# A change to a kernel

A Trainium2 kernel in raw Bass. Each change is traced through the code before it is run; then its result is given, and at the end why.

## The inputs

From the reference program:

~~~python
kernel_name = 'mk_adaln_d2_jaxref_r8_4b4669'
~~~

The reference program's inputs, by name, type and shape:

~~~text
L0_attn_x: float32 [16, 256, 128]
L0_attn_w_q: float32 [128, 1024]
L0_attn_w_kv: float32 [128, 1024]
L0_attn_w_o: float32 [1024, 128]
L0_attn_k_weights: float32 [1, 16, 1, 64]
L0_ffn_norm_weight: float32 [128]
L0_ffn_router_w: float32 [8, 128]
L0_ffn_router_b: float32 [8]
L0_ffn_fc1_w: float32 [8, 512, 128]
L0_ffn_fc1_b: float32 [8, 512]
L0_ffn_fc2_w: float32 [8, 128, 512]
L0_ffn_fc2_b: float32 [8, 128]
L0_c: float32 [16, 128]
L0_wmod: float32 [128, 768]
L1_attn_Wq: float32 [8, 16, 128, 64]
L1_attn_bq: float32 [8, 16, 64]
L1_attn_Wk: float32 [8, 16, 128, 64]
L1_attn_bk: float32 [8, 16, 64]
L1_attn_Wv: float32 [8, 16, 128, 64]
L1_attn_bv: float32 [8, 16, 64]
L1_attn_Wo: float32 [8, 1024, 128]
L1_attn_bo: float32 [8, 128]
L1_attn_ln1_s: float32 [8, 128]
L1_attn_ln1_b: float32 [8, 128]
L1_attn_W1: float32 [8, 128, 512]
L1_attn_b1: float32 [8, 512]
L1_attn_W2: float32 [8, 512, 128]
L1_attn_b2: float32 [8, 128]
L1_attn_ln2_s: float32 [8, 128]
L1_attn_ln2_b: float32 [8, 128]
L1_ffn_Wg: float32 [128, 8]
L1_ffn_We: float32 [8, 128, 128]
L1_ffn_be: float32 [8, 128]
L1_c: float32 [16, 128]
L1_wmod: float32 [128, 768]
~~~

## The kernel

This version passes the check below. Parts that the changes do not touch are left out, as marked.

~~~python
from contextlib import ExitStack
import numpy as np
import concourse.bass as bass
from concourse import mybir
F32 = mybir.dt.float32
F32R = mybir.dt.float32r
BF16 = mybir.dt.bfloat16
I32 = mybir.dt.int32
U32 = mybir.dt.uint32
ALU = mybir.AluOpType
ACT = mybir.ActivationFunctionType
AX = mybir.AxisListType
P = 128
BATCH, SEQ, D = 16, 256, 128
TOKENS = BATCH * SEQ
TILES = TOKENS // P
HEADS, VAL = 16, 64
CH = HEADS * VAL
NC = CH // P
LAYERS = 8
# ... lines 21 to 23 left out
CAP = TOKENS // EXPERTS
MASKED = -1.0e6
MOD_EPS = 1e-5
SA, CA, GA, SB, CB, GB = range(6)
# ... lines 28 to 50 left out
def setup_phase(nc, sem, d, g):
    with ExitStack() as ctx:
        sb = lambda n, s, t=F32: ctx.enter_context(nc.sbuf_tensor(n, s, t))
# ... lines 54 to 77 left out
        def _(pool):
# ... lines 79 to 85 left out
            pool.affine_select(out=g["mask"][:], in_=g["mask"][:], compare_op=ALU.is_ge, fill=MASKED,
                               base=0, pattern=[[-1, P]], channel_multiplier=1).then_inc(made, 1)
            pool.wait_ge(made, 2)
            pool.tensor_copy(g["ident_b"][:], g["ident"][:]).then_inc(made, 1)
            pool.wait_ge(made, 3)
        @block.scalar
        def _(act):
            act.wait_ge(small_in, 48)
            act.activation(cond_e[:], cond[:], ACT.Exp, scale=-1.0).then_inc(exp_done, 1)
            act.wait_ge(exp_done, 1)
        @block.vector
        def _(dve):
# ... lines 98 to 100 left out
            dve.reciprocal(cond_e[:], cond_s[:]).then_inc(silu, 1)
            dve.wait_ge(silu, 2)
            dve.tensor_tensor(cond_s[:], cond[:], cond_e[:], ALU.mult).then_inc(silu, 1)
            dve.tensor_scalar(g["kw"][:], g["kw"][:], 1.0, float(D) ** -0.5, ALU.add, ALU.mult).then_inc(kw_step, 1)
# ... lines 105 to 107 left out
            mod = g["mod"]
            dve.tensor_copy(mod[:], mod_ps[:]).then_inc(mod_step, 1)
            dve.wait_ge(mod_step, 1)
            scales, gates = mod[:, :, CA:CB + 1:3, :], mod[:, :, GA:GB + 1:3, :]
            dve.tensor_scalar(scales, scales, 1.0, None, ALU.add).then_inc(mod_step, 1)
            dve.tensor_scalar(sign[:], gates, 0.0, 2.0, ALU.is_ge, ALU.mult).then_inc(mod_step, 1)
            dve.scalar_tensor_tensor(size[:], gates, -1.0, gates, ALU.mult, ALU.max).then_inc(mod_step, 1)
# ... lines 115 to 117 left out
            dve.scalar_tensor_tensor(gates, size[:], 0.25, sign[:], ALU.max, ALU.mult).then_inc(mod_step, 1)
# ... lines 119 to 121 left out
        def _(pe):
            pe.wait_ge(made, 1)
            pe.wait_ge(silu, 3)
            for k in range(2):
                pe.transpose(ct_ps[:, k, :], cond_s[:, k, :], g["ident"][0:BATCH, 0:BATCH]).then_inc(ct_filled, 1)
            pe.wait_ge(ct_copied, 1)
            pe.wait_ge(wmod_in, 32)
            for k in range(2):
                for j in range(6):
                    last = pe.matmul(mod_ps[:, k, j, :], wmod[:, k, j * D:(j + 1) * D], cond_t[:, k, :],
                                     start=True, stop=True)
            last.then_inc(mod_filled, 1)
def causal_attention_phase(nc, sem, d, g):
    with ExitStack() as ctx:
# ... lines 136 to 141 stand in the diff
        w_o = sb("a_w_o", [P, NC, D])
        stats = sb("a_stats", [P, QT, 6])
        moments = sb("a_moments", [P, QT, 2])
        carrier = sb("a_carrier", [P, 1])
        var_eps = sb("a_var_eps", [P, QT, 1])
# ... lines 147 to 179 stand in the diff
            sp.dma_start(w_raw[:, 0, :], d["w_q"]).then_inc(w_in, 16)
            sp.dma_start(w_raw[:, 1, :], d["w_kv"]).then_inc(w_in, 16)
            sp.dma_start(w_o[:], d["w_o"]).then_inc(w_in, 16)
# ... lines 183 to 189 stand in the diff
                pool.wait_ge(c["rstd_step"], b + 2)
                pool.tensor_tensor(rstd[:], var_eps[:], g["neghalf"][:, 0:QT].unsqueeze(2), ALU.pow).then_inc(c["rstd_ready"], 1)
        @block.scalar
        def _(act):
# ... lines 194 to 480 stand in the diff
        ps = lambda n, s: ctx.enter_context(nc.psum_tensor(n, s, F32))
        GT = 4
        TURNS = TILES // GT
        router_w = sb("r_w", [P, EXPERTS])
        router_b = sb("r_b", [P, EXPERTS])
        stats = sb("r_stats", [P, TILES, 6])
        moments = sb("r_moments", [P, TILES, 2])
        var_eps = sb("r_var_eps", [P, TILES])
        rstd = sb("r_rstd", [P, TILES])
        xn = sb("r_xn", [P, 2, GT, D])
        h_t = sb("r_h_t", [P, 2, GT * P])
        square = sb("r_square", [P, GT, D])
# ... lines 493 to 497 left out
        turned_x = [ps(f"r_turned_x{i}", [P, GT * P]) for i in range(2)]
        turned_h = [ps(f"r_turned_h{i}", [P, GT, D]) for i in range(2)]
        logits_ps = ps("r_logits_ps", [P, GT, EXPERTS])
        w_in, b_in, w_ready, bn_done, stats_ready, var_ready, rstd_ready = (
            sem("r_" + n) for n in "w_in b_in w_ready bn_done stats_ready var_ready rstd_ready".split())
        names = "xn_ready x_turned h_ready logits_filled h_turned squared ms_ready rms_ready hn_ready scaled_ready logits_ready".split()
# ... lines 504 to 507 left out
        def _(sp):
            start_counters(sp, [*c.values(), *hn_stored])
            sp.dma_start(router_w[:], d["router_w"]).then_inc(w_in, 16)
            sp.dma_start(g["norm_w"][:], d["norm_w"]).then_inc(w_in, 16)
            sp.dma_start(router_b[:], d["router_b"].partition_broadcast(P)).then_inc(b_in, 16)
            with sp.Fori(0, TURNS // 2) as m:
                for s in range(2):
                    n = 2 * m + s
                    sp.wait_ge(c["hn_ready"], GT * n + GT + 1)
                    sp.dma_start(g["tokens_dram"][bass.ds(n * GT * P, GT * P), :].rearrange("(t p) d -> p t d", p=P), hn[:, s, :, :])\
# ... lines 518 to 521 left out
        def _(pool):
            tile_rstd(pool, g, moments, var_eps, rstd, stats_ready, var_ready, rstd_ready)
            with pool.Fori(0, TURNS) as n:
# ... lines 525 to 530 left out
        def _(act):
            def modulate(n, s):
                act.wait_ge(c["x_turned"], n + 2)
                for k in range(2):
                    cols = slice(k * SEQ, (k + 1) * SEQ)
                    act.activation(h_t[:, s, cols], turned_x[s][:, cols], ACT.Identity, bias=g["mod"][:, 0, SB, bass.ds(2 * n + k, 1)],
                                   scale=g["mod"][:, 0, CB, bass.ds(2 * n + k, 1)]).then_inc(c["h_ready"], 1)
            def turn(n, s, more):
# ... lines 539 to 544 left out
                for i in range(GT):
                    act.activation(square[:, i, :], turned_h[s][:, i, :], ACT.Square, scale=float(D) ** -0.5,
                                   accum_out=mean_sq[:, i, :]).then_inc(c["squared"], 1)
# ... lines 548 to 550 left out
        def _(dve):
# ... lines 552 to 554 left out
            def normalise(n, s):
                for i in range(GT):
                    dve.tensor_scalar(xn[:, s, i, :], g["x"][:, bass.ds(n * GT + i, 1), :], moments[:, bass.ds(n * GT + i, 1), 0:1],
                                      rstd[:, bass.ds(n * GT + i, 1)], ALU.subtract, ALU.mult).then_inc(c["xn_ready"], 1)
            def turn(n, s, more):
# ... lines 560 to 576 left out
        def _(pe):
            def turn_x(n, s):
                pe.wait_ge(c["xn_ready"], GT * n + GT + 1)
                for i in range(GT):
                    last = pe.transpose(turned_x[s][:, i * P:(i + 1) * P], xn[:, s, i, :], g["ident"][:])
                last.then_inc(c["x_turned"], 1)
            def turn(n, s, more):
# ... lines 584 to 598 left out
def select_phase(nc, sem, d, g):
    with ExitStack() as ctx:
        sb = lambda n, s, t=F32: ctx.enter_context(nc.sbuf_tensor(n, s, t))
        ps = lambda n, s: ctx.enter_context(nc.psum_tensor(n, s, F32))
        ET = [P, EXPERTS, TILES]
        QB = CAP // P
        VALS = 5
# ... lines 606 to 609 left out
        ones = sb("s_ones", [P, P], BF16)
        before = sb("s_before", [P, P], BF16)
# ... lines 612 to 632 left out
        values = sb("s_values", [P, EXPERTS * TILES, QB, VALS], BF16)
# ... lines 634 to 645 left out
        step, prefixed, hot_ready, slotted, split_step = (sem("s_" + n) for n in "step prefixed hot_ready slotted split_step".split())
# ... lines 647 to 802 left out
def experts_phase(nc, sem, d, g):
    with ExitStack() as ctx:
        sb = lambda n, s, t=F32: ctx.enter_context(nc.sbuf_tensor(n, s, t))
        ps = lambda n, s: ctx.enter_context(nc.psum_tensor(n, s, F32))
        QB = CAP // P
        zeros = sb("e_zeros", [P, 8, D])
        bias = sb("e_bias", [LAYERS, 2 * CH])
# ... lines 810 to 825 left out
        turned = [ps(f"e_turned{i}", [P, CAP]) for i in range(2)]
# ... lines 827 to 924 left out
        def _(pe):
# ... lines 926 to 934 left out
            for e in range(EXPERTS + 1):
                if e < EXPERTS:
# ... lines 937 to 941 left out
                    for j in range(NF):
                        if e:
                            pe.wait_ge(c["h_ready"], NF * (e - 1) + j + 1)
                        cols = slice(j * P, (j + 1) * P)
# ... lines 946 to 959 left out
def combine_phase(nc, sem, d, g):
    with ExitStack() as ctx:
        sb = lambda n, s, t=F32: ctx.enter_context(nc.sbuf_tensor(n, s, t))
# ... lines 963 to 966 left out
        ones = sb("c_ones", [P, P])
        gate = [ctx.enter_context(nc.psum_tensor(f"c_gate{i}", [P, 4, D], F32)) for i in range(QX)]
        loaded = [sem(f"c_loaded{q}") for q in range(QX)]
        ones_made, diag_ready, gate_filled, term_ready, x_added = (
            sem("c_" + n) for n in "ones_made diag_ready gate_filled term_ready x_added".split())
# ... lines 972 to 1004 left out
        sb = lambda n, s, t=F32: ctx.enter_context(nc.sbuf_tensor(n, s, t))
        ps = lambda n, s: ctx.enter_context(nc.psum_tensor(n, s, F32))
# ... lines 1007 to 1009 left out
        moments = sb("n_moments", [P, TILES, 2])
        var_eps = sb("n_var_eps", [P, TILES])
        rstd = sb("n_rstd", [P, TILES])
        xn = sb("n_xn", [P, 2, GT, D])
        turned_x = [ps(f"n_turned_x{i}", [P, GT * P]) for i in range(2)]
        xn_ready, x_turned, state_t_ready = (sem("n_" + n) for n in "xn_ready x_turned state_t_ready".split())
        bn_done, stats_ready, var_ready, rstd_ready = (
            sem("n_" + n) for n in "bn_done stats_ready var_ready rstd_ready".split())
# ... lines 1018 to 1052 left out
def stack_phase(nc, sem, d, g):
    UNIT = 4 * P
    UNITS = LAYERS * (TOKENS // UNIT)
# ... lines 1056 to 1058 left out
        sb = lambda n, s, t=F32: ctx.enter_context(nc.sbuf_tensor(n, s, t))
        ps = lambda n, s: ctx.enter_context(nc.psum_tensor(n, s, F32))
# ... lines 1061 to 1065 left out
        w_hi = sb("t_w_hi", [P, 3, CH], F32R)
        w_lo = sb("t_w_lo", [P, 3, CH], F32R)
# ... lines 1068 to 1101 left out
        moments = sb("t_moments", [P, 2, 4, 2])
        var_eps = sb("t_var_eps", [P, 2, 4, 1])
        rstd = sb("t_rstd", [P, 2, 4, 1])
# ... lines 1105 to 1122 left out
        def run(eng, step):
            for t in range(4):
                step(t, t)
            with eng.Fori(0, LAYERS - 1) as layer:
                for i in range(4, 12):
                    step(layer * PER + i, 4 + i, closing=layer + 1 if i == 7 else None, opening=layer + 1 if i == 8 else None)
            for t in range(UNITS - 4, UNITS + 4):
                step(t, t)
# ... lines 1131 to 1180 left out
            def three_pass(out, kind, chunk, s, first):
                cols = slice(chunk * P, (chunk + 1) * P)
                pe.matmul(out, w_hi[:, kind, cols], x_hi[:, s, :], start=first, stop=False, skip_group_check=True)
                pe.matmul(out, w_hi[:, kind, cols], x_lo[:, s, :], start=False, stop=False, skip_group_check=True)
                return pe.matmul(out, w_lo[:, kind, cols], x_hi[:, s, :], start=False, stop=True, skip_group_check=True)
# ... lines 1186 to 1193 left out
            def values(t, s, q, half):
                pe.wait_ge(c["v_drained"], 8 * t + 2 * q + half + 1)
                three_pass(v_ps[:], 2, 2 * q + half, s, True).then_inc(c["v_filled"], 1)
# ... lines 1197 to 1426 left out
            def values(t, s, q, k):
                if k == 0:
                    dve.wait_ge(c["k_ready"], 4 * t + q + 2)
                dve.wait_ge(c["v_filled"], 8 * t + 2 * q + k + 2)
                for n in range(2):
                    last = dve.tensor_tensor_reduce(junk[:, n, :], v_ps[:, n * SEQ:(n + 1) * SEQ],
                                                    feat_k[:, q % 2, k * UNIT + n * SEQ:k * UNIT + (n + 1) * SEQ], 1.0, 0.0,
                                                    ALU.mult, ALU.add, sum_kv[:, s, n, 2 * q + k:2 * q + k + 1])
                last.then_inc(c["v_drained"], 1)
# ... lines 1436 to 1472 left out
            def normalise(u, j, bank, out, rstd_ready, ready):
                dve.wait_ge(rstd_ready, u + 2)
                for i in range(4):
                    dve.tensor_scalar(out[:, i * P:(i + 1) * P], bank[:, i * P:(i + 1) * P], moments[:, j, i, 0:1], rstd[:, j, i, :],
                                      ALU.subtract, ALU.mult).then_inc(ready, 1)
# ... lines 1478 to 1621 left out
        turned = [ctx.enter_context(nc.psum_tensor(f"x_turned{i}", [P, GT, D], F32)) for i in range(2)]
        gated_ready, turned_back, x_added = (sem("x_" + n) for n in "gated_ready turned_back x_added".split())
# ... lines 1624 to 1649 left out
def top2_phase(nc, sem, d, g):
    with ExitStack() as ctx:
        sb = lambda n, s, t=F32: ctx.enter_context(nc.sbuf_tensor(n, s, t))
        ps = lambda n, s: ctx.enter_context(nc.psum_tensor(n, s, F32))
        GT = 4
        TURNS = TILES // GT
        ROW = [P, GT, EXPERTS]
        w_gate = sb("m_w_gate", [P, EXPERTS])
        w_raw = sb("m_w_raw", [P, EXPERTS * D])
        w_hi = sb("m_w_hi", [P, EXPERTS * D], F32R)
        w_lo = sb("m_w_lo", [P, EXPERTS * D], F32R)
        w_bias = sb("m_w_bias", [GT * EXPERTS, GT, D])
        order = sb("m_order", [P, EXPERTS])
        ones = sb("m_ones", [P, P])
# ... lines 1664 to 1666 left out
        moments = sb("m_moments", [P, TILES, 2])
        var_eps = sb("m_var_eps", [P, TILES])
        rstd = sb("m_rstd", [P, TILES])
        xn = sb("m_xn", [P, GT, D])
        h = sb("m_h", [P, GT * P])
        h_hi = sb("m_h_hi", [P, 2, GT * P], F32R)
        h_lo = sb("m_h_lo", [P, 2, GT * P], F32R)
# ... lines 1674 to 1679 left out
        first = sb("m_first", ROW)
# ... lines 1681 to 1687 left out
        bias = sb("m_bias", [P, 2, GT, D])
# ... lines 1689 to 1694 left out
        w_in, b_in, b_zeroed, w_hi_ready, w_split, made, diag_ready, gate_filled, gate_copied, bn_done, stats_ready, var_ready, rstd_ready = (
            sem("m_" + n) for n in "w_in b_in b_zeroed w_hi_ready w_split made diag_ready gate_filled gate_copied bn_done stats_ready "
                                   "var_ready rstd_ready".split())
# ... lines 1698 to 1705 left out
            sp.sem_inc(c["x_added"], 1)
# ... lines 1707 to 1734 left out
                    pool.tensor_tensor(x, x, gated[:], ALU.add).then_inc(c["x_added"], 1)
# ... lines 1736 to 1745 left out
            def modulate(n, s):
                act.wait_ge(c["h_filled"], n + 2)
                for k in range(2):
                    cols = slice(k * SEQ, (k + 1) * SEQ)
                    act.activation(h[:, cols], h_ps[:, cols], ACT.Identity, bias=g["mod"][:, 1, SB, bass.ds(2 * n + k, 1)],
                                   scale=g["mod"][:, 1, CB, bass.ds(2 * n + k, 1)]).then_inc(c["h_ready"], 1)
                act.wait_ge(c["h_ready"], 2 * n + 3)
                act.activation(h_hi[:, s, :], h[:], ACT.Copy).then_inc(c["h_hi_ready"], 1)
# ... lines 1754 to 1770 left out
            def normalise(n):
                for i in range(GT):
                    dve.tensor_scalar(xn[:, i, :], g["x"][:, bass.ds(n * GT + i, 1), :], moments[:, bass.ds(n * GT + i, 1), 0:1],
                                      rstd[:, bass.ds(n * GT + i, 1)], ALU.subtract, ALU.mult).then_inc(c["xn_ready"], 1)
            def split_h(n, s):
                dve.wait_ge(c["h_hi_ready"], n + 2)
                dve.tensor_tensor(h_lo[:, s, :], h[:], h_hi[:, s, :].bitcast(F32), ALU.subtract).then_inc(c["h_split"], 1)
# ... lines 1778 to 1851 left out
            def turn_x(n):
                pe.wait_ge(c["xn_ready"], GT * n + GT + 1)
                for i in range(GT):
                    last = pe.transpose(h_ps[:, i * P:(i + 1) * P], xn[:, i, :], g["ident"][:])
                last.then_inc(c["h_filled"], 1)
            def logits(n):
                pe.wait_ge(c["h_ready"], 2 * n + 3)
                for i in range(GT):
                    last = pe.matmul(logits_ps[:, i, :], h[:, i * P:(i + 1) * P], w_gate[:], start=True, stop=True)
                last.then_inc(c["logits_filled"], 1)
# ... lines 1862 to 1905 left out
        def sem(name):
            used.append(ctx.enter_context(nc.semaphore(name)))
            return used[-1]
# ... lines 1909 to 1914 left out
def program(nc, d, out):
    with ExitStack() as ctx:
        sb = lambda n, s, t=F32: ctx.enter_context(nc.sbuf_tensor(n, s, t))
        g = {
            "x": sb("x", [P, TILES, D]),
            "mod": sb("mod", [P, 2, 6, BATCH]),
            "kw": sb("kw", [P, NC]),
            "ident": sb("ident", [P, P]),
            "ident_b": sb("ident_b", [P, P], BF16),
            "mask": sb("mask", [P, P], BF16),
# ... lines 1925 to 1927 left out
            "picked_in": [ctx.enter_context(nc.semaphore(f"e_picked_in{i}")) for i in range(EXPERTS)],
            "added": [ctx.enter_context(nc.semaphore(f"e_added{i}")) for i in range(EXPERTS)],
# ... lines 1930 to 1994 left out
~~~

## The check

Each version is built for the chip and then run in the instruction-level simulator with its race detector on. The run must end, and the outputs must be finite and agree with the reference within bounds. A version can fail by a data race, a semaphore race, a deadlock, NaN or inf, wrong values, a read of memory that it has not written, or a refusal by the build. The simulator fills memory that was never written with NaN and refuses most reads of bytes that still belong to an earlier tile.

## Change 1, to the kernel above

~~~diff
--- before.py
+++ after.py
@@ -136,6 +136,8 @@
         sb = lambda n, s, t=F32: ctx.enter_context(nc.sbuf_tensor(n, s, t))
         ps = lambda n, s: ctx.enter_context(nc.psum_tensor(n, s, F32))
         QT = SEQ // P
+        PAIRS = HEADS // 2
+        UNITS = BATCH * PAIRS
         w_raw = sb("a_w_raw", [P, 2, CH])
         w_hi = sb("a_w_hi", [P, 2, CH], F32R)
         w_lo = sb("a_w_lo", [P, 2, CH], F32R)
@@ -147,33 +149,44 @@
         rstd = sb("a_rstd", [P, QT, 1])
         xn = sb("a_xn", [P, QT, D])
         h = sb("a_h", [P, SEQ])
-        h_hi = sb("a_h_hi", [P, SEQ], F32R)
-        h_lo = sb("a_h_lo", [P, SEQ], F32R)
+        h_hi = sb("a_h_hi", [P, 2, SEQ], F32R)
+        h_lo = sb("a_h_lo", [P, 2, SEQ], F32R)
         q_t = sb("a_q_t", [P, NC, SEQ])
         kv_t = sb("a_kv_t", [P, NC, SEQ])
-        kv_tok = sb("a_kv_tok", [P, QT, HEADS, VAL + 1])
-        negmax = sb("a_negmax", [P, HEADS // 2, 4])
-        probs = sb("a_probs", [P, 2, 2, 384])
+        kv_tok = sb("a_kv_tok", [P, QT, NC, P])
+        negmax = sb("a_negmax", [P, PAIRS, 4])
+        probs = sb("a_probs", [P, 4, 2, 384])
+        sums = sb("a_sums", [P, 4, 2, 2])
+        inv = sb("a_inv", [P, 4, 2, 2])
         probs_t = sb("a_probs_t", [P, 2, 2, 384])
-        inv = sb("a_inv", [P, 2, 2, 1])
-        y = sb("a_y", [P, QT, HEADS, VAL])
-        y_t = sb("a_y_t", [P, NC, SEQ])
+        y_t = sb("a_y_t", [P, 2, NC, SEQ])
         o_t = sb("a_o_t", [P, SEQ])
         pair = [ps(f"a_pair{i}", [P, 2, 512]) for i in range(2)]
-        bank = [pair[i // 2][:, i % 2, :] for i in range(4)]
-        turn = [ps(f"a_turn{i}", [P, 512]) for i in range(2)]
-        av = ps("a_av", [P, 2, 2, VAL + 1])
-        misc = ps("a_misc", [P, 512])
-        w_in, w_split_hi, w_split_lo, ones = (sem(n) for n in ("a_w_in", "a_w_split_hi", "a_w_split_lo", "a_ones"))
-        names = ("bn_done stats_ready rstd_step rstd_ready xn_ready h_filled h_ready h_hi_ready h_split q_filled q_drained kv_filled "
-                 "kv_drained kvtok_filled kvtok_drained logits_ready negmax_ready probs_ready turned0 turned1 "
-                 "probs_t_ready0 probs_t_ready1 av_ready inv_ready y_ready y_turned0 y_turned1 y_t_ready0 y_t_ready1 o_filled o_ready "
-                 "o_turned x_added").split()
+        turn = ps("a_turn", [P, 2, 512])
+        av = ps("a_av", [P, 2, SEQ])
+        spare = av[:, 1, :].rearrange("p (i t) -> p i t", i=QT)
+        misc = ps("a_misc", [P, 2, SEQ])
+        w_in, w_split_hi, w_split_lo = (sem(n) for n in ("a_w_in", "a_w_split_hi", "a_w_split_lo"))
+        names = ("bn_done stats_ready rstd_step rstd_ready xn_ready h_filled h_ready h_hi_ready h_split qkv_filled q_drained "
+                 "kv_drained kvtok_filled kvtok_drained logits_ready negmax_ready probs_ready inv_ready norm_ready turned "
+                 "probs_t_ready0 probs_t_ready1 av_ready y_t_ready o_filled o_ready o_turned x_added").split()
         c = {n: sem("a_" + n) for n in names}
-        turned, probs_t_ready = (c["turned0"], c["turned1"]), (c["probs_t_ready0"], c["probs_t_ready1"])
-        y_turned, y_t_ready = (c["y_turned0"], c["y_turned1"]), (c["y_t_ready0"], c["y_t_ready1"])
+        probs_t_ready = (c["probs_t_ready0"], c["probs_t_ready1"])
         block = ctx.enter_context(nc.Block())
-        PAIRS = HEADS // 2
+        def run(eng, step):
+            for k in range(-8, 8):
+                step(0, k)
+            with eng.Fori(0, BATCH // 2 - 1) as j:
+                for k in range(8, 24):
+                    step(j, k)
+            for k in range(8, 23):
+                step(BATCH // 2 - 1, k)
+        def live(j, k):
+            return not isinstance(j, int) or 0 <= 2 * PAIRS * j + k < UNITS
+        unit = lambda j, k: 2 * PAIRS * j + k
+        image = lambda j, k: 2 * j + k // PAIRS
+        opens = lambda k: k % PAIRS == 0
+        ends = lambda k: k % PAIRS == PAIRS - 1
         @block.sync
         def _(sp):
             start_counters(sp, c.values())
@@ -183,7 +196,6 @@
             sp.wait_ge(w_in, 48)
         @block.gpsimd
         def _(pool):
-            pool.memset(kv_tok[:, :, :, VAL:VAL + 1], 1.0).then_inc(ones, 1)
             with pool.Fori(0, BATCH) as b:
                 pool.wait_ge(c["stats_ready"], QT * b + QT + 1)
                 pool.tensor_tensor(var_eps[:], moments[:, :, 1:2], g["mod_eps"][:, 0:QT].unsqueeze(2), ALU.add).then_inc(c["rstd_step"], 1)
@@ -194,287 +206,249 @@
             act.wait_ge(w_in, 48)
             for k in range(2):
                 act.activation(w_hi[:, k, :], w_raw[:, k, :], ACT.Copy).then_inc(w_split_hi, 1)
-            def modulate(b):
+            def drain_q(j, k):
+                act.wait_ge(c["qkv_filled"], unit(j, k) + 2)
+                if unit(0, k) >= PAIRS or not isinstance(j, int) or j:
+                    act.wait_ge(c["logits_ready"], unit(j, k) - PAIRS + 2)
+                at = k % PAIRS
+                act.activation(q_t[:, at, :], misc[:, 0, :], ACT.Copy, scale=g["kw"][:, at:at + 1]).then_inc(c["q_drained"], 1)
+            def drain_kvtok(j, k):
+                act.wait_ge(c["kvtok_filled"], unit(j, k) + 2)
+                act.activation(kv_tok[:, :, k % PAIRS, :], spare, ACT.Copy).then_inc(c["kvtok_drained"], 1)
+            def modulate(j, k):
+                b = image(j, k)
                 act.wait_ge(c["h_filled"], b + 2)
-                act.activation(h[:], misc[:, 0:SEQ], ACT.Identity, bias=g["mod"][:, 0, SA, bass.ds(b, 1)],
-                               scale=g["mod"][:, 0, CA, bass.ds(b, 1)]).then_inc(c["h_ready"], 1)
-            def drain_q(b, j):
-                act.wait_ge(c["q_filled"], 4 * b + j + 2)
-                for k in range(2):
-                    last = act.activation(q_t[:, 2 * j + k, :], bank[j][:, k * SEQ:(k + 1) * SEQ], ACT.Copy,
-                                          scale=g["kw"][:, 2 * j + k:2 * j + k + 1])
-                last.then_inc(c["q_drained"], 1)
-            def drain_y(b, j):
-                act.wait_ge(y_turned[1], 2 * b + j + 2)
-                act.activation(y_t[:, 4 * j:4 * j + 4, P:SEQ], turn[1][:].rearrange("p (c t) -> p c t", c=4), ACT.Copy)\
-                   .then_inc(y_t_ready[1], 1)
-            def gate_o(b):
+                act.activation(h[:].rearrange("p (i t) -> p i t", i=QT), spare, ACT.Identity,
+                               bias=g["mod"][:, 0, SA, bass.ds(b, 1)], scale=g["mod"][:, 0, CA, bass.ds(b, 1)]).then_inc(c["h_ready"], 1)
+            def drain_probs(j, k):
+                act.wait_ge(c["turned"], unit(j, k) + 2)
+                act.activation(probs_t[:, k % 2, 1, :], turn[:, 1, 0:384], ACT.Copy).then_inc(probs_t_ready[1], 1)
+            def exponentials(j, k):
+                s, at = k % 4, k % PAIRS
+                act.wait_ge(c["negmax_ready"], unit(j, k) + 2)
+                for head in range(2):
+                    act.activation(probs[:, s, head, 0:P], pair[k % 2][:, head, 0:P], ACT.Exp, bias=negmax[:, at, head:head + 1],
+                                   accum_out=sums[:, s, 0, head:head + 1])
+                    last = act.activation(probs[:, s, head, P:384], pair[k % 2][:, head, P:384], ACT.Exp,
+                                          bias=negmax[:, at, 2 + head:3 + head], accum_out=sums[:, s, 1, head:head + 1])
+                last.then_inc(c["probs_ready"], 1)
+            def gate_o(j, k):
+                b = image(j, k)
                 act.wait_ge(c["o_filled"], b + 2)
-                act.activation(o_t[:], misc[:, 0:SEQ], ACT.Copy, scale=g["mod"][:, 0, GA, bass.ds(b, 1)]).then_inc(c["o_ready"], 1)
-            def heads(b, last_turn):
-                for p in range(PAIRS + 1):
-                    if p < PAIRS:
-                        s = p % 2
-                        act.wait_ge(c["negmax_ready"], PAIRS * b + p + 2)
-                        if p >= 2:
-                            act.wait_ge(turned[1], PAIRS * b + p)
-                        for k in range(2):
-                            act.activation(probs[:, s, k, 0:P], pair[s][:, k, 0:P], ACT.Exp,
-                                           bias=negmax[:, p, k:k + 1])
-                            last = act.activation(probs[:, s, k, P:384], pair[s][:, k, P:384],
-                                                  ACT.Exp, bias=negmax[:, p, 2 + k:3 + k])
-                        last.then_inc(c["probs_ready"], 1)
-                    if p >= 1:
-                        act.wait_ge(turned[1], PAIRS * b + p + 1)
-                        if p >= 3:
-                            act.wait_ge(c["av_ready"], PAIRS * b + p - 1)
-                        act.activation(probs_t[:, (p - 1) % 2, 1, :], turn[1][:, 0:384], ACT.Copy).then_inc(probs_t_ready[1], 1)
-                    if p == 5 and not last_turn:
-                        modulate(b + 1)
-            def turn_of(b, first=False, last=False):
-                if not first:
-                    drain_y(b - 1, 0)
-                drain_q(b, 0)
-                drain_q(b, 1)
-                if not first:
-                    drain_y(b - 1, 1)
-                drain_q(b, 2)
-                drain_q(b, 3)
-                if not first:
-                    gate_o(b - 1)
-                heads(b, last)
-            modulate(0)
-            turn_of(0, first=True)
-            with act.Fori(1, BATCH - 1) as b:
-                turn_of(b)
-            turn_of(BATCH - 1, last=True)
-            drain_y(BATCH - 1, 0)
-            drain_y(BATCH - 1, 1)
-            gate_o(BATCH - 1)
+                act.activation(o_t[:], misc[:, 0, :], ACT.Copy, scale=g["mod"][:, 0, GA, bass.ds(b, 1)]).then_inc(c["o_ready"], 1)
+            def drain_y(j, k):
+                act.wait_ge(c["av_ready"], unit(j, k) + 2)
+                act.activation(y_t[:, k // PAIRS % 2, k % PAIRS, :], av[:, 0, :], ACT.Copy).then_inc(c["y_t_ready"], 1)
+            def step(j, k):
+                if live(j, k + 1):
+                    drain_q(j, k + 1)
+                if live(j, k):
+                    drain_kvtok(j, k)
+                if live(j, k + 6) and opens(k + 6):
+                    modulate(j, k + 6)
+                if live(j, k - 1):
+                    exponentials(j, k - 1)
+                if live(j, k - 5) and ends(k - 5):
+                    gate_o(j, k - 5)
+                if live(j, k - 4):
+                    drain_y(j, k - 4)
+                if live(j, k - 3):
+                    drain_probs(j, k - 3)
+            run(act, step)
         @block.vector
         def _(dve):
             for k in range(2):
                 dve.wait_ge(w_split_hi, k + 1)
                 dve.tensor_tensor(w_lo[:, k, :], w_raw[:, k, :], w_hi[:, k, :].bitcast(F32), ALU.subtract).then_inc(w_split_lo, 1)
-            def stats_of(b):
+            def drain_kv(j, k):
+                dve.wait_ge(c["q_drained"], unit(j, k) + 2)
+                if unit(0, k) >= PAIRS or not isinstance(j, int) or j:
+                    dve.wait_ge(c["logits_ready"], unit(j, k) - PAIRS + 2)
+                dve.tensor_copy(kv_t[:, k % PAIRS, :], misc[:, 1, :]).then_inc(c["kv_drained"], 1)
+            def scale_probs(j, k):
+                s = k % 4
+                dve.wait_ge(c["probs_ready"], unit(j, k) + 2)
+                dve.reciprocal(inv[:, s, :, :], sums[:, s, :, :]).then_inc(c["inv_ready"], 1)
+                dve.wait_ge(c["inv_ready"], unit(j, k) + 2)
+                for head in range(2):
+                    dve.tensor_scalar(probs[:, s, head, 0:P], probs[:, s, head, 0:P], inv[:, s, 0, head:head + 1], None, ALU.mult)
+                    last = dve.tensor_scalar(probs[:, s, head, P:384], probs[:, s, head, P:384], inv[:, s, 1, head:head + 1], None, ALU.mult)
+                last.then_inc(c["norm_ready"], 1)
+            def normalise(j, k):
+                b = image(j, k)
+                dve.wait_ge(c["rstd_ready"], b + 2)
+                for i in range(QT):
+                    dve.tensor_scalar(xn[:, i, :], g["x"][:, bass.ds(b * QT + i, 1), :], moments[:, i, 0:1], rstd[:, i, :],
+                                      ALU.subtract, ALU.mult).then_inc(c["xn_ready"], 1)
+            def split_h(j, k):
+                b, s = image(j, k), k // PAIRS % 2
+                dve.wait_ge(c["h_ready"], b + 2)
+                dve.tensor_copy(h_hi[:, s, :], h[:]).then_inc(c["h_hi_ready"], 1)
+                dve.wait_ge(c["h_hi_ready"], b + 2)
+                dve.tensor_tensor(h_lo[:, s, :], h[:], h_hi[:, s, :].bitcast(F32), ALU.subtract).then_inc(c["h_split"], 1)
+            def find_moments(j, k):
+                b = image(j, k)
                 for i in range(QT):
                     dve.bn_stats(stats[:, i, :], g["x"][:, bass.ds(b * QT + i, 1), :]).then_inc(c["bn_done"], 1)
-            def moments_of(b):
                 dve.wait_ge(c["bn_done"], QT * b + QT + 1)
                 dve.memset(carrier[:], 0.0)
                 for i in range(QT):
                     dve.bn_aggr(moments[:, i, :], stats[:, i, :]).then_inc(c["stats_ready"], 1)
-            def normalise(b):
-                dve.wait_ge(c["rstd_ready"], b + 2)
-                for i in range(QT):
-                    dve.tensor_scalar(xn[:, i, :], g["x"][:, bass.ds(b * QT + i, 1), :], moments[:, i, 0:1], rstd[:, i, :],
-                                      ALU.subtract, ALU.mult).then_inc(c["xn_ready"], 1)
-            def split_h(b):
-                dve.wait_ge(c["h_ready"], b + 2)
-                dve.tensor_copy(h_hi[:], h[:]).then_inc(c["h_hi_ready"], 1)
-                dve.wait_ge(c["h_hi_ready"], b + 2)
-                dve.tensor_tensor(h_lo[:], h[:], h_hi[:].bitcast(F32), ALU.subtract).then_inc(c["h_split"], 1)
-            def drain_y(b, j):
-                dve.wait_ge(y_turned[0], 2 * b + j + 2)
-                dve.tensor_copy(y_t[:, 4 * j:4 * j + 4, 0:P], turn[0][:].rearrange("p (c t) -> p c t", c=4))\
-                   .then_inc(y_t_ready[0], 1)
-            def drain_kv(b, j):
-                dve.wait_ge(c["kv_filled"], 4 * b + j + 2)
-                dve.tensor_copy(kv_t[:, 2 * j:2 * j + 2, :], bank[j].rearrange("p (c t) -> p c t", c=2))\
-                   .then_inc(c["kv_drained"], 1)
-            def drain_kvtok(b, j):
-                i, half = j // 2, j % 2
-                dve.wait_ge(c["kvtok_filled"], 4 * b + j + 2)
-                dve.tensor_copy(kv_tok[:, i, 8 * half:8 * half + 8, 0:VAL],
-                                turn[j % 2][:].rearrange("p (h v) -> p h v", v=VAL)).then_inc(c["kvtok_drained"], 1)
-            def add_x(b):
+            def drain_probs(j, k):
+                dve.wait_ge(c["turned"], unit(j, k) + 2)
+                dve.tensor_copy(probs_t[:, k % 2, 0, :], turn[:, 0, 0:384]).then_inc(probs_t_ready[0], 1)
+            def add_x(j, k):
+                b = image(j, k)
                 x_b = g["x"][:, bass.ds(b * QT, QT), :]
                 dve.wait_ge(c["o_turned"], b + 2)
-                dve.tensor_tensor(x_b, x_b, misc[:, SEQ:2 * SEQ].rearrange("p (i d) -> p i d", i=QT), ALU.add)\
-                   .then_inc(c["x_added"], 1)
-            def heads(b, last_turn):
-                for p in range(PAIRS + 2):
-                    if p < PAIRS:
-                        s = p % 2
-                        dve.wait_ge(c["logits_ready"], PAIRS * b + p + 2)
-                        dve.tensor_reduce(negmax[:, p, 0:2], pair[s][:, :, 0:P],
-                                          AX.X, ALU.max, negate=True)
-                        dve.tensor_reduce(negmax[:, p, 2:4], pair[s][:, :, P:384],
-                                          AX.X, ALU.max, negate=True).then_inc(c["negmax_ready"], 1)
-                    if 1 <= p <= PAIRS:
-                        dve.wait_ge(turned[0], PAIRS * b + p + 1)
-                        if p >= 3:
-                            dve.wait_ge(c["av_ready"], PAIRS * b + p - 1)
-                        dve.tensor_copy(probs_t[:, (p - 1) % 2, 0, :], turn[0][:, 0:384]).then_inc(probs_t_ready[0], 1)
-                    if p >= 2:
-                        dve.wait_ge(c["av_ready"], PAIRS * b + p)
-                        dve.reciprocal(inv[:], av[:, :, :, VAL:VAL + 1]).then_inc(c["inv_ready"], 1)
-                        dve.wait_ge(c["inv_ready"], PAIRS * b + p)
-                        dve.tensor_tensor(y[:, :, 2 * (p - 2):2 * (p - 2) + 2, :], av[:, :, :, 0:VAL],
-                                          inv[:].broadcast_to([P, 2, 2, VAL]), ALU.mult).then_inc(c["y_ready"], 1)
-                    if not last_turn:
-                        if p == 1:
-                            stats_of(b + 1)
-                        if p == 2:
-                            moments_of(b + 1)
-                        if p == 4:
-                            normalise(b + 1)
-                        if p == 7:
-                            split_h(b + 1)
-            def turn_of(b, first=False, last=False):
-                if not first:
-                    drain_y(b - 1, 0)
-                    drain_y(b - 1, 1)
-                drain_kv(b, 0)
-                drain_kv(b, 1)
-                if not first:
-                    add_x(b - 1)
-                drain_kv(b, 2)
-                drain_kv(b, 3)
-                for j in range(4):
-                    drain_kvtok(b, j)
-                heads(b, last)
-            stats_of(0)
-            moments_of(0)
-            normalise(0)
-            split_h(0)
-            turn_of(0, first=True)
-            with dve.Fori(1, BATCH - 1) as b:
-                turn_of(b)
-            turn_of(BATCH - 1, last=True)
-            drain_y(BATCH - 1, 0)
-            drain_y(BATCH - 1, 1)
-            add_x(BATCH - 1)
+                dve.tensor_tensor(x_b, x_b, spare, ALU.add).then_inc(c["x_added"], 1)
+            def find_max(j, k):
+                at = k % PAIRS
+                dve.wait_ge(c["logits_ready"], unit(j, k) + 2)
+                dve.tensor_reduce(negmax[:, at, 0:2], pair[k % 2][:, :, 0:P], AX.X, ALU.max, negate=True)
+                dve.tensor_reduce(negmax[:, at, 2:4], pair[k % 2][:, :, P:384], AX.X, ALU.max, negate=True).then_inc(c["negmax_ready"], 1)
+            def step(j, k):
+                if live(j, k + 6) and opens(k + 6):
+                    normalise(j, k + 6)
+                if live(j, k - 2):
+                    scale_probs(j, k - 2)
+                if live(j, k + 5) and opens(k + 5):
+                    split_h(j, k + 5)
+                if live(j, k + 1):
+                    drain_kv(j, k + 1)
+                if live(j, k - 7) and ends(k - 7):
+                    add_x(j, k - 7)
+                if live(j, k - 3):
+                    drain_probs(j, k - 3)
+                if live(j, k + 8) and opens(k + 8):
+                    find_moments(j, k + 8)
+                if live(j, k):
+                    find_max(j, k)
+            run(dve, step)
             dve.wait_ge(c["x_added"], BATCH + 1)
         @block.tensor
         def _(pe):
-            pe.wait_ge(ones, 1)
             pe.wait_ge(w_split_lo, 2)
-            def three_pass(out, w, chunk):
+            def three_pass(out, w, chunk, s):
                 cols = slice(chunk * P, (chunk + 1) * P)
-                pe.matmul(out, w_hi[:, w, cols], h_hi[:], start=True, stop=False)
-                pe.matmul(out, w_hi[:, w, cols], h_lo[:], start=False, stop=False)
-                return pe.matmul(out, w_lo[:, w, cols], h_hi[:], start=False, stop=True)
-            def turn_x(b):
+                pe.matmul(out, w_hi[:, w, cols], h_hi[:, s, :], start=True, stop=False, skip_group_check=True)
+                pe.matmul(out, w_hi[:, w, cols], h_lo[:, s, :], start=False, stop=False, skip_group_check=True)
+                return pe.matmul(out, w_lo[:, w, cols], h_hi[:, s, :], start=False, stop=True, skip_group_check=True)
+            def fill_qkv(j, k):
+                u, b, chunk, s = unit(j, k), image(j, k), k % PAIRS, k // PAIRS % 2
+                if opens(k):
+                    pe.wait_ge(c["h_split"], b + 2)
+                if chunk == 6 and (not isinstance(b, int) or b >= 1):
+                    pe.wait_ge(c["o_ready"], b + 1)
+                if not isinstance(u, int) or u >= 1:
+                    pe.wait_ge(c["kv_drained"], u + 1)
+                three_pass(misc[:, 0, :], 0, chunk, s)
+                three_pass(misc[:, 1, :], 1, chunk, s).then_inc(c["qkv_filled"], 1)
+            def turn_kv(j, k):
+                u, b, chunk = unit(j, k), image(j, k), k % PAIRS
+                pe.wait_ge(c["kv_drained"], u + 2)
+                if not isinstance(u, int) or u >= 1:
+                    pe.wait_ge(c["kvtok_drained"], u + 1)
+                if not isinstance(u, int) or u >= 5:
+                    pe.wait_ge(c["y_t_ready"], u - 3)
+                if chunk == 3 and (not isinstance(b, int) or b < BATCH - 1):
+                    pe.wait_ge(c["h_ready"], b + 3)
+                if chunk == 7 and (not isinstance(b, int) or b >= 1):
+                    pe.wait_ge(c["x_added"], b + 1)
+                for i in range(QT):
+                    last = pe.transpose(spare[:, i, :], kv_t[:, chunk, i * P:(i + 1) * P], g["ident"][:])
+                last.then_inc(c["kvtok_filled"], 1)
+            def turn_probs(j, k):
+                u, s = unit(j, k), k % 4
+                pe.wait_ge(c["norm_ready"], u + 2)
+                for head in range(2):
+                    if not isinstance(u, int) or u >= 1:
+                        pe.wait_ge(probs_t_ready[head], u + 1)
+                    for m in range(3):
+                        last = pe.transpose(turn[:, head, m * P:(m + 1) * P], probs[:, s, head, m * P:(m + 1) * P], g["ident"][:])
+                last.then_inc(c["turned"], 1)
+            def values(j, k):
+                u, b, at = unit(j, k), image(j, k), k % PAIRS
+                for head in range(2):
+                    pe.wait_ge(probs_t_ready[head], u + 2)
+                if not isinstance(u, int) or u >= 1:
+                    pe.wait_ge(c["y_t_ready"], u + 1)
+                pe.wait_ge(c["kvtok_drained"], u + (6 if live(j, k + 4) else 2))
+                if at == 6 and (not isinstance(b, int) or b + 2 < BATCH):
+                    pe.wait_ge(c["h_ready"], b + 4)
+                if at == 2 and (not isinstance(b, int) or b >= 1):
+                    pe.wait_ge(c["x_added"], b + 1)
+                for head in range(2):
+                    rows = slice(head * VAL, (head + 1) * VAL)
+                    pe.matmul(av[rows, 0, :], kv_tok[:, 0, at, rows], probs_t[:, k % 2, head, 0:SEQ],
+                              start=True, stop=False, skip_group_check=True)
+                for head in range(2):
+                    rows = slice(head * VAL, (head + 1) * VAL)
+                    last = pe.matmul(av[rows, 0, P:SEQ], kv_tok[:, 1, at, rows], probs_t[:, k % 2, head, SEQ:384],
+                                     start=False, stop=True, skip_group_check=True)
+                last.then_inc(c["av_ready"], 1)
+            def turn_x(j, k):
+                b = image(j, k)
                 pe.wait_ge(c["xn_ready"], QT * b + QT + 1)
+                if not isinstance(b, int) or b >= 1:
+                    pe.wait_ge(c["kvtok_drained"], unit(j, k) - 6 + 2)
                 for i in range(QT):
-                    last = pe.transpose(misc[:, i * P:(i + 1) * P], xn[:, i, :], g["ident"][:])
+                    last = pe.transpose(spare[:, i, :], xn[:, i, :], g["ident"][:])
                 last.then_inc(c["h_filled"], 1)
-            def fill_q(b, j):
-                for k in range(2):
-                    last = three_pass(bank[j][:, k * SEQ:(k + 1) * SEQ], 0, 2 * j + k)
-                last.then_inc(c["q_filled"], 1)
-            def fill_kv(b, j):
-                pe.wait_ge(c["q_drained"], 4 * b + j + 2)
-                for k in range(2):
-                    last = three_pass(bank[j][:, k * SEQ:(k + 1) * SEQ], 1, 2 * j + k)
-                last.then_inc(c["kv_filled"], 1)
-            def turn_kv(b, j):
-                i, half = j // 2, j % 2
-                pe.wait_ge(c["kv_drained"], 4 * b + (3 if half == 0 else 5))
-                if j >= 2:
-                    pe.wait_ge(c["kvtok_drained"], 4 * b + j)
-                for k in range(4):
-                    last = pe.transpose(turn[j % 2][:, k * P:(k + 1) * P], kv_t[:, 4 * half + k, i * P:(i + 1) * P], g["ident"][:])
-                last.then_inc(c["kvtok_filled"], 1)
-            def turn_y(b, j):
+            def turn_o(j, k):
+                b = image(j, k)
+                pe.wait_ge(c["o_ready"], b + 2)
+                if live(j, k + 7):
+                    pe.wait_ge(c["kvtok_drained"], unit(j, k) + 7 + 2)
                 for i in range(QT):
-                    if j == 1:
-                        pe.wait_ge(y_t_ready[i], 2 * b + 2)
-                    for k in range(4):
-                        last = pe.transpose(turn[i][:, k * P:(k + 1) * P],
-                                            y[:, i, 8 * j + 2 * k:8 * j + 2 * k + 2, :].rearrange("p h v -> p (h v)"), g["ident"][:])
-                    last.then_inc(y_turned[i], 1)
-            def fill_o(b):
-                for j in range(NC):
-                    if j % 4 == 0:
-                        for i in range(QT):
-                            pe.wait_ge(y_t_ready[i], 2 * b + j // 4 + 2)
-                    last = pe.matmul(misc[:, 0:SEQ], w_o[:, j, :], y_t[:, j, :], start=(j == 0), stop=(j == NC - 1))
+                    last = pe.transpose(spare[:, i, :], o_t[:, i * P:(i + 1) * P], g["ident"][:])
+                last.then_inc(c["o_turned"], 1)
+            def fill_o(j, k):
+                u, b, s = unit(j, k), image(j, k), k // PAIRS % 2
+                pe.wait_ge(c["y_t_ready"], u + 2)
+                if live(j, k + 6):
+                    pe.wait_ge(c["q_drained"], u + 6 + 2)
+                    pe.wait_ge(c["kv_drained"], u + 6 + 2)
+                for chunk in range(NC):
+                    last = pe.matmul(misc[:, 0, :], w_o[:, chunk, :], y_t[:, s, chunk, :], start=(chunk == 0), stop=(chunk == NC - 1),
+                                     skip_group_check=True)
                 last.then_inc(c["o_filled"], 1)
-            def turn_o(b):
-                pe.wait_ge(c["o_ready"], b + 2)
-                for i in range(QT):
-                    last = pe.transpose(misc[:, SEQ + i * P:SEQ + (i + 1) * P], o_t[:, i * P:(i + 1) * P], g["ident"][:])
-                last.then_inc(c["o_turned"], 1)
-            def heads(b, first, last_turn):
-                for p in range(PAIRS + 2):
-                    if p < PAIRS:
-                        s = p % 2
-                        if p >= 2:
-                            pe.wait_ge(c["probs_ready"], PAIRS * b + p)
-                        rows = [slice(k * VAL, (k + 1) * VAL) for k in range(2)]
-                        for k in range(2):
-                            pe.matmul(pair[s][:, k, 0:P], q_t[rows[k], p, 0:P], kv_t[rows[k], p, 0:P],
-                                      start=True, stop=False, skip_group_check=True)
-                        for k in range(2):
-                            pe.matmul(pair[s][:, k, P:384], q_t[rows[k], p, P:SEQ], kv_t[rows[k], p, :],
-                                      start=False, stop=False, skip_group_check=True)
-                        for k in range(2):
-                            for at in (0, 2 * P):
-                                last = pe.matmul(pair[s][:, k, at:at + P], g["ident_b"][:], g["mask"][:],
-                                                 start=False, stop=True, skip_group_check=True)
-                        last.then_inc(c["logits_ready"], 1)
-                    if 1 <= p <= PAIRS:
-                        s = (p - 1) % 2
-                        pe.wait_ge(c["probs_ready"], PAIRS * b + p + 1)
-                        for k in range(2):
-                            if p >= 2:
-                                pe.wait_ge(probs_t_ready[k], PAIRS * b + p)
-                            for m in range(3):
-                                last = pe.transpose(turn[k][:, m * P:(m + 1) * P], probs[:, s, k, m * P:(m + 1) * P], g["ident"][:])
-                            last.then_inc(turned[k], 1)
-                    if p >= 2:
-                        s = (p - 2) % 2
-                        if p >= 3:
-                            pe.wait_ge(c["y_ready"], PAIRS * b + p - 1)
-                        for k in range(2):
-                            head = 2 * (p - 2) + k
-                            pe.wait_ge(probs_t_ready[k], PAIRS * b + p)
-                            pe.matmul(av[:, 0, k, :], probs_t[:, s, k, 0:P], kv_tok[:, 0, head, :], start=True, stop=True)
-                            pe.matmul(av[:, 1, k, :], probs_t[:, s, k, P:2 * P], kv_tok[:, 0, head, :], start=True, stop=False)
-                            last = pe.matmul(av[:, 1, k, :], probs_t[:, s, k, 2 * P:3 * P], kv_tok[:, 1, head, :],
-                                             start=False, stop=True)
-                        last.then_inc(c["av_ready"], 1)
-                    if p == 5 and not last_turn:
-                        if not first:
-                            pe.wait_ge(c["x_added"], b + 1)
-                        turn_x(b + 1)
-            def turn_of(b, first=False, last=False):
-                pe.wait_ge(c["h_split"], b + 2)
-                if not first:
-                    pe.wait_ge(c["probs_ready"], PAIRS * b + 1)
-                fill_q(b, 0)
-                if not first:
-                    pe.wait_ge(c["y_ready"], PAIRS * b + 1)
-                    turn_y(b - 1, 0)
-                fill_q(b, 1)
-                fill_q(b, 2)
-                if not first:
-                    turn_y(b - 1, 1)
-                fill_q(b, 3)
-                fill_kv(b, 0)
-                if not first:
-                    fill_o(b - 1)
-                fill_kv(b, 1)
-                if not first:
-                    turn_o(b - 1)
-                fill_kv(b, 2)
-                fill_kv(b, 3)
-                for j in range(4):
-                    turn_kv(b, j)
-                pe.wait_ge(c["kvtok_drained"], 4 * b + 5)
-                heads(b, first, last)
-            turn_x(0)
-            turn_of(0, first=True)
-            with pe.Fori(1, BATCH - 1) as b:
-                turn_of(b)
-            turn_of(BATCH - 1, last=True)
-            pe.wait_ge(c["y_ready"], PAIRS * BATCH + 1)
-            for j in range(2):
-                turn_y(BATCH - 1, j)
-            fill_o(BATCH - 1)
-            turn_o(BATCH - 1)
+            def logits(j, k):
+                u, at, out = unit(j, k), k % PAIRS, pair[k % 2]
+                pe.wait_ge(c["q_drained"], u + 2)
+                pe.wait_ge(c["kv_drained"], u + 2)
+                if not isinstance(u, int) or u >= 2:
+                    pe.wait_ge(c["probs_ready"], u)
+                rows = [slice(head * VAL, (head + 1) * VAL) for head in range(2)]
+                for head in range(2):
+                    pe.matmul(out[:, head, 0:P], q_t[rows[head], at, 0:P], kv_t[rows[head], at, 0:P],
+                              start=True, stop=False, skip_group_check=True)
+                for head in range(2):
+                    pe.matmul(out[:, head, P:384], q_t[rows[head], at, P:SEQ], kv_t[rows[head], at, :],
+                              start=False, stop=False, skip_group_check=True)
+                for head in range(2):
+                    for cols in (0, 2 * P):
+                        last = pe.matmul(out[:, head, cols:cols + P], g["ident_b"][:], g["mask"][:],
+                                         start=False, stop=True, skip_group_check=True)
+                last.then_inc(c["logits_ready"], 1)
+            def step(j, k):
+                if live(j, k + 1):
+                    fill_qkv(j, k + 1)
+                if live(j, k):
+                    turn_kv(j, k)
+                if live(j, k - 3):
+                    turn_probs(j, k - 3)
+                if live(j, k + 6) and opens(k + 6):
+                    turn_x(j, k + 6)
+                if live(j, k - 7) and ends(k - 7):
+                    turn_o(j, k - 7)
+                if live(j, k):
+                    logits(j, k)
+                if live(j, k - 5) and ends(k - 5):
+                    fill_o(j, k - 5)
+                if live(j, k - 4):
+                    values(j, k - 4)
+            run(pe, step)
 def router_phase(nc, sem, d, g):
     with ExitStack() as ctx:
         sb = lambda n, s, t=F32: ctx.enter_context(nc.sbuf_tensor(n, s, t))
~~~

### Trace

1. Hunks in order.
 - Buffers: `h_hi`/`h_lo` gain 2 slots; `kv_tok` is `[P, QT, NC, P]` with no ones column; `probs` has 4 slots; `sums` is new; `inv` becomes `[P, 4, 2, 2]`; `y` goes; `y_t` gains 2 slots; `turn` covers two banks; `av` is `[P, 2, SEQ]` with `spare` as its second half; `misc` is split in two.
 - Schedule: `run`, `live`, `unit`, `image`. Pool loses the ones memset.
 - ACT, DVE and PE bodies become one skewed step per head pair.

2. Space. PSUM: `pair` takes 4 banks, `turn` 2, `av` 2·256·4 = 2048 B so 1, `misc` 1, making 8 of 8. SBUF: `probs` +6 KiB, `h_hi`/`h_lo` +2 KiB; `y_t` +8 KiB balances the removed `y` at 8 KiB. The growth is small.

3. Trip ranges. The prologue takes steps -8..7, the loop j=0..6 with k=8..23 (steps 8..119), and the tail j=7 with k=8..22 (steps 120..134). `find_moments(0)` falls at -8 and `turn_o(15)` at 127+7 = 134. In the loop the largest unit named is 96+31 = 127 and the smallest is 8-7 = 1, so treating symbolic `live` as true is exact. Slot parity `k // PAIRS % 2` equals image parity, since j contributes 2j.

4. Counters. The waits treat counters as starting at 1, so `u + 2` means unit u done. Beyond that starting 1, each counter has one incrementing engine; `probs_t_ready` is kept as two, DVE's and ACT's.

5. `misc`, one bank. Can ACT and DVE read it together? `drain_kv` waits `q_drained` for its own unit, so DVE follows ACT. `fill_qkv(u)` waits `kv_drained, u + 1`, unit u-1. `fill_o(b)` runs at step 8b+12 and waits q and kv of unit 8b+13, just filled. `fill_qkv(8b+14)` has chunk 6, image b+1, and waits `o_ready` for image b. For b=15, unit 133 is not live, but `turn_kv(127)` already waited `kv_drained` 127. The second `start=True` clears bits of the bank, not the finished q data, as the Trainium skill's PSUM page states.

6. `av` and `spare`, one bank, is the delicate place. `turn_kv(u)` waits kvtok u-1 and `y_t_ready, u - 3`, unit u-5, the latest `values` issued. `values(u-4)` then waits `kvtok_drained` of unit u and `y_t_ready` of unit u-5. Neither collides with ACT.

7. `turn_x(b)` at step 8b-6 waits kvtok 8b-6, after `turn_kv` already waited for y. The same step's `values` is unit 8(b-2)+6, at=6, waiting `h_ready` for image b. For b=1 (step 2) no `values` is live, and `turn_kv(3)` waits `h_ready` of image 1. The next `turn_kv` always has chunk 3 and carries that wait.

8. `turn_o(b)` at step 8b+14: does `add_x` on DVE read beside ACT's `drain_y`? `turn_kv(8b+14)` first waited y of 8b+9; `values(8b+10)` has at=2 and waits `x_added` for image b; `turn_kv(8b+15)` has chunk 7 and waits it too. Tail: `turn_o(14)` is at step 126, followed by `values(122)`, at=2. `turn_o(15)` follows `fill_o(15)`, which waited y 127. No pair of engines meets in this bank.

9. Rings. `exponentials(u)` reuses the slot of u-4: it waits negmax u, which comes from `logits(u)`, issued after `turn_probs(u-3)`; PE matmuls complete in program order. `sums` follows the same chain. `probs_t` slot: `turn_probs(u)` comes after `values(u-2)`, and its `turned` gates both drains. `kv_tok` slot: `turn_kv(u)` follows `values(u-8)`. `q_t`/`kv_t`: drains wait `logits_ready` of u-8, beginning at unit 8. `negmax`: `logits(u)` waits `probs_ready` u-2. `turn` waits u-1 per head. `y_t`: image b+2 begins at step 8b+20, `fill_o(b)` at 8b+12.

10. Front end. `find_moments(b+1)` at step 8b follows `normalise(b)` at 8b-6, which waited `rstd_ready`. `modulate(b)` overwrites `h` after `h_filled` b; PE had already waited `h_split` b-1 at step 8b-9. `h_hi` slot b%2 was last read at step 8b-10, before `turn_x(b)`. `xn` is covered by DVE's earlier `h_ready` wait. `o_t` is covered by `o_filled` following the earlier `turn_o`.

11. Arithmetic. `probs_t` columns are keys0×q0, keys0×q1, keys1×q1. The first `values` matmul covers 0:SEQ with `kv_tok[:, 0]`; the second adds keys1 to P:SEQ. Output partitions `rows` are the chunk's channels, as `w_o[:, chunk, :]` needs. Head 1's `start=True` touches quadrants 2-3 only, leaving head 0's bits, and no PE write intervenes before accumulation. Scaling by `inv[:, s, tile, head]` matches how `sums` is filled. `reciprocal` is followed by a wait before its use as scalar, closing the same-engine stale read that the Trainium skill's VectorE page warns about.

12. Operands. Output starts at partitions 0 and 64, legal column tiles. `add_x` has one PSUM input. Could unstopped columns 0:P of `av` upset the group check on `spare`? The old `logits` left P:2P of `pair` unstopped under the same flag, then ran checked `fill_q` and vector reads there, so the flag demonstrably tolerates it.

13. Cycles at step u. ACT's `modulate` needs `turn_x`, which needs `norm_ready` u-3 (DVE step u-1) and `probs_t_ready` u-4 (ACT step u-1). DVE's `add_x` needs `turn_o`, needing kvtok u, which ACT does second; its kv input was drained in step u-1. `fill_o` needs q and kv of u+1, early on both queues. `values` needs transposes drained one step before. `exponentials(u-1)` needs the previous step's `find_max`. Everything points to an earlier step or earlier place.

14. The removed `ones` wait goes with its memset; `w_split_lo` still covers the weights, `w_o` included through `w_in, 48`. The riskiest access is `add_x` reading `spare` beside `av` row 0, closed by `pe.wait_ge(c["x_added"], b + 1)` at `at == 2` and by `y_t_ready, u - 3`. The forecast is a pass.

Verdict before the run: it passes the check (chance of passing: 88 in 100).

### Result

The version passed the check. It also gave the right result on a Trainium2 chip.

## Why change 1 passed

A near version failed with a data race:

~~~text
PsumBankConflict: PSUM bank conflict (core 0): PE WRITE(a_misc) and the earlier DVE READ(a_misc) both use PSUM bank 7, partitions 0-31, and nothing orders them: the earlier instruction is DVE instruction #23 and engine PE is only synchronized with DVE instructions through #22.
Prior Instruction I-776 : DVE TensorCopy wait:S[a_q_drained]>=2 out=[dt.float32@a_kv_t_set:[[2048, 128], [1, 256]]] in=[dt.float32@a_misc_set+256:[[512, 128], [1, 256]]]  update:S[a_kv_drained]++1
[cut]
~~~

From that version to this one:

~~~diff
--- before.py
+++ after.py
@@ -342,8 +342,6 @@
                     pe.wait_ge(c["o_ready"], b + 1)
                 if not isinstance(u, int) or u >= 1:
-                    pe.wait_ge(c["q_drained"], u + 1)
+                    pe.wait_ge(c["kv_drained"], u + 1)
                 three_pass(misc[:, 0, :], 0, chunk, s)
-                if not isinstance(u, int) or u >= 1:
-                    pe.wait_ge(c["kv_drained"], u + 1)
                 three_pass(misc[:, 1, :], 1, chunk, s).then_inc(c["qkv_filled"], 1)
             def turn_kv(j, k):
~~~

The place where the near version broke is `misc`. It is one 2048-byte bank: q sits in `misc[:, 0, :]` and kv in `misc[:, 1, :]`. ACT drains the first half, DVE the second, and PE refills both for the next unit.

`fill_qkv` begins with `pe.wait_ge(c["kv_drained"], u + 1)`, ahead of both `three_pass` calls. That covers DVE's read of the previous unit. It covers ACT's read too, because `drain_kv` itself waits for `q_drained` of its own unit.

In the near version, only `q_drained` stood before the q half. The `kv_drained` wait came after it. ACT's increment frees PE and starts DVE at the same moment, so PE writes columns 0 to 255 while DVE may read columns 256 to 511. The message shows this: the DVE TensorCopy waits for `a_q_drained` at 2, reads `a_misc_set+256` and writes `kv_t` chunk 0. That is `drain_kv` of unit 0, so the PE write is likely the first q matmul of unit 1.

The columns are disjoint, but the message faults shared use of bank 7. The PSUM skill page gives the same rule: two engines on one bank and quadrant collide, whichever bytes they touch.

The bank of `av` and `spare` is held the same way, by `y_t_ready`, `kvtok_drained`, `h_ready` and `x_added`.

The trace in hindsight. The forecast was right. Step 5 decided it: it names `kv_drained, u + 1`, the wait that the near version lacked before the q half, and the fact that DVE follows ACT, which holds in both versions. Steps 6 to 8 close the `av`/`spare` bank.

Step 7 is false in "The next `turn_kv` always has chunk 3". For image 0, `turn_x` runs at step -6 and the next live `turn_kv` is unit 0, chunk 0. There `fill_qkv(0)` has already waited `h_split` at 2, so `modulate(0)` is finished. For images 1 to 15 the claim holds.

The pass settles step 12's doubt about unstopped columns 0:P of `av`, and step 13's search for a cycle. Only the starting value of 1 in step 4 rests on left-out lines: the body of `start_counters` is not printed, and the step read that value off the waits.

To carry over. When a change puts two engines' operands in halves of one PSUM bank, check that PE's first write to either half waits for the last reader of both, not only for the reader of the half it overwrites.
